# A change to a kernel

A Trainium2 kernel in raw Bass. Each change is traced through the code before it is run; then its result is given, and at the end why.

## The inputs

The reference program's inputs, by name, type and shape:

~~~text
L0_attn_u: float32 [2, 512, 256]
L0_attn_in_proj_kernel: float32 [256, 1288]
L0_attn_conv1d_weight: float32 [768, 4]
L0_attn_conv1d_bias: float32 [768]
L0_attn_dt_bias: float32 [8]
L0_attn_A_log: float32 [8]
L0_attn_D: float32 [8]
L0_attn_norm_weight: float32 [512]
L0_attn_out_proj_kernel: float32 [512, 256]
L0_ffn_in_gamma: float32 [256]
L0_ffn_in_beta: float32 [256]
L0_ffn_agg_w: float32 [256, 256]
L0_ffn_agg_b: float32 [256]
L0_ffn_pn_gamma: float32 [256]
L0_ffn_pn_beta: float32 [256]
L0_ffn_d1_w: float32 [256, 1024]
L0_ffn_d1_b: float32 [1024]
L0_ffn_d2_w: float32 [1024, 256]
L0_ffn_d2_b: float32 [256]
L0_ffn_bc_w: float32 [256, 256]
L0_ffn_bc_b: float32 [256]
L0_ffn_gate_w: float32 [256, 256]
L0_ffn_gate_b: float32 [256]
L0_ffn_out_gamma: float32 [256]
L0_ffn_out_beta: float32 [256]
~~~

## The kernel

This version passes the check below. Parts that the changes do not touch are left out, as marked.

~~~python
from contextlib import ExitStack
import concourse.bass as bass
from concourse import mybir
F32 = mybir.dt.float32
BF16 = mybir.dt.bfloat16
F32R = mybir.dt.float32r
AX = mybir.AxisListType
ALU = mybir.AluOpType
ACT = mybir.ActivationFunctionType
P = 128
def macaron_program(nc: bass.Bass, a, out):
    NB, L, D = a["u"].shape
    KT = D // P
    NT = NB * L // P
    NC = L // P
    DI, CW = a["out_proj"].shape[0], a["conv_w"].shape[1]
# ... lines 17 to 21 left out
    H = a["d1_w"].shape[1]
    HT = H // P
    STEPS = 4
    PAIRS = NT // 2
    LAST = [NC * (b + 1) - 1 for b in range(NB)]
    ORDER = LAST + [i for i in range(NT) if i not in LAST]
    EPS_LN, EPS_FFN = 1e-5, 1e-6
    with ExitStack() as ctx:
        def sb(name, shape, dt=F32):
            return ctx.enter_context(nc.sbuf_tensor(name, shape, dt))
# ... lines 32 to 37 left out
        bank = [x[:, :] for x in banks]
        x_sb = [sb(f"x{n}", [P, NT, D]) for n in range(3)]
# ... lines 40 to 47 left out
        yd = sb("yd", [P, 2, DI])
        ident = sb("ident", [P, P])
        ones = sb("ones", [P, P])
# ... lines 51 to 59 stand in the diff
        w_gate = sb("w_gate", [P, KT, D])
        w_agg = sb("w_agg", [P, KT, D])
        w_bc = sb("w_bc", [P, KT, D])
# ... lines 63 to 69 stand in the diff
        ROWS = [[("in_gamma", KT), ("in_beta", KT), ("agg_b", KT), ("pn_gamma", KT), ("pn_beta", KT)],
                [("d2_b", KT), ("d1_b", HT), ("norm_w", XT), ("conv_b", CT)]]
        row_at, n_rows = {}, [0, 0]
# ... lines 73 to 76 left out
        rows = [yd[0:n_rows[g], 0, g * P:(g + 1) * P] for g in range(2)]
        xl = yd[0:NB * KT, 0, 2 * P:3 * P]
        cols = [sb(f"cols{g}", [P, n_rows[g]]) for g in range(2)]
        def col(name):
            g, at, n = row_at[name]
            return cols[g][:, at:at + n]
# ... lines 83 to 111 left out
        xsq = sb("xsq", [P, KT, NB])
# ... lines 113 to 143 stand in the diff
        usq = flat_cv[:, 2 * DI:3 * DI]
        xc = sb("xc", [P, CT, NB * L])
# ... lines 146 to 152 stand in the diff
            return w[:, q % 2 * n:(q % 2 + 1) * n]
# ... lines 154 to 175 left out
        GT = sb("GT", [P, 2, P])
# ... lines 177 to 182 stand in the diff
        xdt = xw
        S_first = x_sb[0][:, :, :].rearrange("p t n -> p (t n)").rearrange("p (s n) -> p s n", n=DI)
# ... lines 185 to 188 left out
        ld_xl, ld_agg, ld_gate, ld_bc, ld_aff, ld_head, ld_in, ld_conv, ld_out = map(
            sem, "ld_xl ld_agg ld_gate ld_bc ld_aff ld_head ld_in ld_conv ld_out".split())
        ld_rows = [sem(f"ld_rows{g}") for g in range(2)]
        ld_x = [sem(f"ld_x{b}") for b in range(NB)]
        ld_d = [sem(n) for n in ("ld_d1_first", "ld_d1_second", "ld_d2_first", "ld_d2_second")]
        consts_zeroed, consts_done, gamma_ready, beta_ready, out_scaled = map(
            sem, "consts_zeroed consts_done gamma_ready beta_ready out_scaled".split())
        rows_T, cols_ready = map(sem, "rows_T cols_ready".split())
        bn_done, ag_done, ve_done, rstd_done, nb_done, nb_in_done, xn_first, xn_mamba, xn2_done, xnn_done = map(
            sem, "bn_done ag_done ve_done rstd_done nb_done nb_in_done xn_first xn_mamba xn2_done xnn_done".split())
        last_ve_done, last_rstd_done = map(sem, "last_ve_done last_rstd_done".split())
        xnT_ps, xnT_done, gate_ps, sg_done = map(sem, "xnT_ps xnT_done gate_ps sg_done".split())
        w_in_hi, w_in_lo, xnT_hi, xnT_lo = map(sem, "w_in_hi w_in_lo xnT_hi xnT_lo".split())
        xnT2_ps, xnT2_done, gate2_ps, sg2_done = map(sem, "xnT2_ps xnT2_done gate2_ps sg2_done".split())
# ... lines 203 to 221 stand in the diff
        xt_ps, xt_done, xdt_done, xw_done, xD_done, st_ps, Sd_done, S_done = map(
            sem, "xt_ps xt_done xdt_done xw_done xD_done st_ps Sd_done S_done".split())
        y_ps, yoff_ps, yo_done, yd_done, xo_done, u_done, ss_done, se_done, sr_done = map(
# ... lines 225 to 230 left out
        def as_row(v):
            return v.rearrange("(o n) -> o n", o=1)
        def every_partition(v):
            return as_row(v).to_broadcast([P, v.shape[0]])
        def all_of(n):
            return 16 * n
# ... lines 237 to 245 left out
        def offs(p):
            return sum(i % NC > 0 for i in ORDER[:p])
        THOUGHT_AT = NB + 1
# ... lines 249 to 258 stand in the diff
            for b in range(NB):
                sp.dma_start(x_sb[0][:, NC * b:NC * (b + 1), :], x_tiles[:, NC * b:NC * (b + 1), :]).then_inc(ld_x[b], 16)
            sp.dma_start(rows_gate_b, as_row(a["gate_b"]).to_broadcast([2, D])).then_inc(ld_gate, 16)
            sp.dma_start(gam[:, :], every_partition(a["out_gamma"])).then_inc(ld_aff, 16)
            sp.dma_start(bet[:, :], every_partition(a["out_beta"])).then_inc(ld_aff, 16)
            for n, name in enumerate(("dt_bias", "A_log", "D")):
# ... lines 265 to 272 stand in the diff
            for p, i in enumerate(ORDER):
                sp.wait_ge(x_done, NT + p + 1)
                sp.dma_start(out_tiles[:, i, :], x_sb[3][:, i, :]).then_inc(stored, 16)
# ... lines 276 to 284 stand in the diff
                               pattern=[[1, P]], channel_multiplier=-1).then_inc(consts_done, 1)
            pool.affine_select(out=after[:, :], in_=after[:, :], compare_op=ALU.is_gt, fill=0.0, base=0,
                               pattern=[[-1, P]], channel_multiplier=1).then_inc(consts_done, 1)
            def inv_root(dst, src, n):
                return pool.tensor_tensor(dst, src, mhalf[:, 0:1].to_broadcast([P, n]), ALU.pow)
            def ln_rstd(k):
                pool.wait_ge(ve_done, k + 1)
                n = slice(bn_before[k], bn_before[k + 1])
                inv_root(rstd[:, n], ve[:, n], len(LN_TILES[k])).then_inc(rstd_done, 1)
            def thought_rstd(n):
                pool.wait_ge(vs_done, n + 2)
                inv_root(rs[:, :], vs[:, :], NB).then_inc(rs_done, 1)
            def add_beta(x, part):
# ... lines 298 to 323 stand in the diff
                pool.tensor_tensor(o[:, pair, :], o[:, pair, :], xn[:, pair, :], ALU.add).then_inc(o_done, 1)
# ... lines 325 to 364 left out
                pool.tensor_scalar(w_out[:, t, :], w_out[:, t, :], col("norm_w")[:, t:t + 1], None, ALU.mult).then_inc(out_scaled, 1)
# ... lines 366 to 420 left out
            ln_rstd(OUT2 + 2)
# ... lines 422 to 434 stand in the diff
                dst, done = (xnT1, xnT_done) if r == 0 else (xnT[:, 0, :, :], xnT_hi)
                act.activation(dst[:, :, 2 * P * g:2 * P * (g + 1)], bank[n % 2].rearrange("p (t n) -> p t n", t=KT),
                               ACT.Copy).then_inc(done, 1)
            def gate(i):
                act.wait_ge(gate_ps, i + 1)
                act.activation(sg[:, i, :], bank[(2, 3, 6, 7)[i % 4]][:, 0:D], ACT.Tanh, scale=0.5).then_inc(sg_done, 1)
            def gelu(n):
                act.wait_ge(hb_done, NB * (n + 1))
                if n >= 1:
                    act.wait_ge(d2_ps, n)
                act.activation(Hh[:, :, 0, :], hb[:, :, :], ACT.Gelu).then_inc(gelu_done, 1)
# ... lines 446 to 452 left out
            def mid(q):
                act.wait_ge(w_left, 2 * (q + 1))
                act.activation(part(q, 1), w_rest[q], ACT.Copy).then_inc(w_mid, 1)
            def in_hi(t):
                act.wait_ge(ld_in, 16)
                act.activation(w_in[:, 0, t, :], raw_in[:, t, :], ACT.Copy).then_inc(w_in_hi, 1)
            def first_pair(g):
                at = bn_before[g]
                act.wait_ge(nb_in_done, g + 1)
# ... lines 462 to 495 stand in the diff
            for i in range(NC, NT):
                gate(i)
            def normalise_pair(g):
                at = bn_before[MAMBA[g]]
# ... lines 500 to 614 left out
        def _(pe):
# ... lines 616 to 636 left out
            def gate(i):
                if i == 0:
                    pe.wait_ge(ld_gate, all_of(2))
                if i >= 4:
                    pe.wait_ge(sg_done, i - 3)
                pe.wait_ge(xnT_done, i // 2 + 1)
                dst = bank[(2, 3, 6, 7)[i % 4]][:, 0:D]
                for t in range(KT):
                    pe.matmul(dst, xnT1[:, t, i * P:(i + 1) * P], w_gate[:, t, :], start=(t == 0), stop=False)
                if i == 0:
                    pe.wait_ge(ones_r_done, 1)
                    pe.wait_ge(gate_b_done, 2)
                pe.matmul(dst, ones_r[:, :], gate_b_parts[:, :], start=False, stop=True).then_inc(gate_ps, 1)
            def average(at, t, moving):
                return pe.matmul(bank[5][:, at:at + NB], avg[:, :], moving, start=(t == 0), stop=(t == KT - 1))
# ... lines 652 to 668 left out
            def thought_agg(f):
# ... lines 670 to 673 left out
                width = NB + 1 if f == 0 else NB
                for m in range(KT):
                    at = m * (NB + 1)
                    for t in range(KT):
                        last = pe.matmul(bank[4][:, at:at + width], w_agg[:, t, m * P:(m + 1) * P], xg[:, t, 0:width],
# ... lines 679 to 732 stand in the diff
                    for t in range(KT):
# ... lines 734 to 741 stand in the diff
                        for t in range(HT):
                            last = pe.matmul(bank[5][:, AT_DOWN + m * 3 * NB:AT_DOWN + (m + 1) * 3 * NB], w_d2[:, c, t, m * P:(m + 1) * P],
# ... lines 744 to 751 stand in the diff
                    for t in range(KT):
                        last = pe.matmul(bank[4][:, b * D:(b + 1) * D], th_rep[:, t, b, :], w_bc[:, t, :], start=False,
                                         stop=(b == NB - 1 and t == KT - 1))
                last.then_inc(bc_ps, 1)
# ... lines 756 to 777 stand in the diff
            turn(1, 0)
            turn(1, 1)
# ... lines 780 to 979 left out
        def _(dve):
# ... lines 981 to 995 left out
            def without_high(q, at, to):
                dve.wait_ge(w_hi, q + 1)
                if q < KT:
                    dve.scalar_tensor_tensor(out=w_rest[q][:, at:to], in0=raw[q][:, at:to], scalar=col("pn_gamma")[:, q:q + 1],
                                             in1=part(q, 0)[:, at:to], op0=ALU.mult, op1=ALU.subtract).then_inc(w_left, (to - at) // 512)
                else:
                    dve.tensor_tensor(w_rest[q][:, at:to], raw[q][:, at:to], part(q, 0)[:, at:to], ALU.subtract).then_inc(w_left, (to - at) // 512)
            def low(q, at, to):
                dve.wait_ge(w_mid, q + 1)
                dve.tensor_tensor(part(q, 2)[:, at:to], w_rest[q][:, at:to], part(q, 1)[:, at:to], ALU.subtract).then_inc(w_lo, (to - at) // 512)
# ... lines 1006 to 1009 left out
            over_t = lambda v: v.unsqueeze(1).to_broadcast([P, KT, NB])
            agg_out = bank[4][:, 0:KT * (NB + 1)].rearrange("p (t c) -> p t c", t=KT)
            def centring():
                dve.wait_ge(consts_done, 3)
# ... lines 1014 to 1019 stand in the diff
# ... lines 1020 to 1023 left out
                dve.tensor_tensor(xsq[:, :, :], xc_col[:, :, :], xc_col[:, :, :], ALU.mult).then_inc(xl_done, 1)
# ... lines 1025 to 1032 stand in the diff
                dve.tensor_copy(d2b[:, :, 0, :], wide(col("d2_b"))).then_inc(d2b_done, 1)
# ... lines 1034 to 1037 left out
            def first_thought():
                dve.wait_ge(agg_ps, 1)
                dve.tensor_tensor(c0[:, :], agg_out[:, :, NB], col("agg_b"), ALU.add).then_inc(c0_done, 1)
                dve.wait_ge(c0_done, 1)
                dve.wait_ge(rs_done, 1)
# ... lines 1043 to 1121 stand in the diff
                    dve.scalar_tensor_tensor(out=c1b[:, :, b], in0=gW[:, :], scalar=nmrs[:, b:b + 1], in1=c1[:, :], op0=ALU.mult,
# ... lines 1123 to 1131 stand in the diff
                                             op1=ALU.add).then_inc(hb_done, 1)
# ... lines 1133 to 1139 stand in the diff
                dve.wait_ge(d2_ps, n + 1)
                dve.tensor_reduce(T[:, :, 0, :], bank[5][:, AT_DOWN:AT_DOWN + KT * 3 * NB].rearrange("p (t c b) -> p t b c", t=KT, c=3),
# ... lines 1142 to 1149 stand in the diff
            def gated(i):
                b = i // NC
                dve.scalar_tensor_tensor(out=o[:, i, :], in0=sg[:, i, :], scalar=1.0, in1=bank[4][:, b * D:(b + 1) * D],
                                         op0=ALU.add, op1=ALU.mult).then_inc(ob_done, 1)
            def out_centred(k):
                for n, i in enumerate(LN_TILES[k]):
                    dve.scalar_tensor_tensor(out=o[:, i, :], in0=o[:, i, :], scalar=mv[:, bn_before[k] + n, 0:1], in1=gam[:, :],
                                             op0=ALU.subtract, op1=ALU.mult).then_inc(og_done, 1)
            def out_added(f, before, k):
# ... lines 1159 to 1165 stand in the diff
            tiles_of = lambda t: lambda n, i: t[:, i, :]
            x = x_sb[0]
            def first_bn(i):
                dve.wait_ge(ld_x[i // NC], 16)
                dve.bn_stats(bn[:, i, :], x[:, i, :]).then_inc(bn_done, 1)
            def first_ve(g):
                for i in PAIR[g]:
                    dve.wait_ge(bn_done, i + 1)
                    dve.bn_aggr(mv[:, i, :], bn[:, i, :]).then_inc(ag_done, 1)
                dve.wait_ge(ag_done, 2 * g + 2)
                dve.tensor_scalar(ve[:, 2 * g:2 * g + 2], mv[:, 2 * g:2 * g + 2, 1], EPS_LN, None, ALU.add).then_inc(ve_done, 1)
            def first_bias(g):
                dve.wait_ge(rstd_done, g + 1)
                dve.scalar_tensor_tensor(out=nb_in[:, 2 * g:2 * g + 2], in0=mv[:, 2 * g:2 * g + 2, 0], scalar=-1.0, in1=rstd[:, 2 * g:2 * g + 2],
                                         op0=ALU.mult, op1=ALU.mult).then_inc(nb_in_done, 1)
# ... lines 1181 to 1252 stand in the diff
                    dve.wait_ge(sg_done, i + 1)
# ... lines 1254 to 1259 left out
            def mamba_bias(g):
                at = bn_before[MAMBA[g]]
# ... lines 1262 to 1264 left out
            dve.wait_ge(gamma_ready, 1)
# ... lines 1266 to 1271 stand in the diff
            out_stats(1)
# ... lines 1273 to 1413 left out
            for p in range(NT):
# ... lines 1415 to 1421 stand in the diff
                    masked(p + 1)
# ... lines 1423 to 1456 left out
                    dve.tensor_tensor(xg[:, :, 0:NB], bank[5][:, AT_IN:AT_IN + KT * NB].rearrange("p (t b) -> p t b", t=KT), wide(col("in_gamma")),
                                      ALU.mult).then_inc(xg_done, 1)
# ... lines 1459 to 1513 left out
~~~

## The check

Each version is built for the chip and then run in the instruction-level simulator with its race detector on. The run must end, and the outputs must be finite and agree with the reference within bounds. A version can fail by a data race, a semaphore race, a deadlock, NaN or inf, wrong values, a read of memory that it has not written, or a refusal by the build. The simulator fills memory that was never written with NaN and refuses most reads of bytes that still belong to an earlier tile.

## Change 1, to the kernel above

~~~diff
--- before.py
+++ after.py
@@ -51,9 +51,8 @@
         avg = sb("avg", [P, P])
         tri = sb("tri", [P, P])
         after_r = sb("after_r", [P, P], F32R)
-        ones_r = sb("ones_r", [2, P], F32R)
+        ones_r = sb("ones_r", [P, P], F32R)
         mhalf = sb("mhalf", [P, 1])
-        half_row = sb("half_row", [1, P])
         NI = a["in_proj"].shape[1]
         w_in = sb("w_in", [P, 2, KT, NI], F32R)
         w_out = sb("w_out", [P, XT, D])
@@ -63,7 +62,7 @@
         w_d1 = sb("w_d1", [P, 3, KT, H], BF16)
         w_d2 = sb("w_d2", [P, 3, HT, D], BF16)
         conv_w = sb("conv_w", [P, CT, CW])
-        gate_b_parts = sb("gate_b_parts", [2, D], F32R)
+        gate_b_parts = sb("gate_b_parts", [P, D], F32R)
         gam = sb("gam", [P, D])
         bet = sb("bet", [P, D])
         head_par = sb("head_par", [P, 3, NH])
@@ -113,31 +112,28 @@
         xg = sb("xg", [P, KT, NB + 1])
         c0 = sb("c0", [P, KT])
         th = sb("th", [P, NB, KT, NB])
-        tg = sb("tg", [P, KT, NB + 2])
-        dc = sb("dc", [P, KT, NB])
-        dcb = sb("dcb", [P, KT, NB])
-        sq = sb("sq", [P, KT, NB])
-        T = sb("T", [P, KT, 4, NB])
+        T = sb("T", [P, KT, 7, NB])
         Hh = sb("Hh", [P, HT, 3, NB])
         d2b = sb("d2b", [P, KT, 3, NB])
         def high(t):
             return t.bitcast(BF16)[:, :, :, 1::2]
         T_high, H_high, d2b_high = high(T[:, :, :, :]), high(Hh[:, :, :, :]), high(d2b[:, :, :, :])
         ident_b = sb("ident_b", [P, P], BF16)
-        centre = sb("centre", [P, 2, P], BF16)
+        centre = sb("centre", [P, 3, P], BF16)
         mu = sb("mu", [P, 2, NB])
         m2 = sb("m2", [P, NB])
-        dmean = sb("dmean", [P, NB])
+        moments = sb("moments", [P, 2, NB])
         vs = sb("vs", [P, NB])
         rs = sb("rs", [P, NB])
         nmrs = sb("nmrs", [P, NB])
         gW = sb("gW", [P, HT])
         c1 = sb("c1", [P, HT])
+        c1_half = sb("c1_half", [P, HT])
         c1b = sb("c1b", [P, HT, NB])
         hs = sb("hs", [P, HT, NB])
         hb = sb("hb", [P, HT, NB])
         warm = sb("warm", [P, 1])
-        row_bc_b = sb("row_bc_b", [1, NB, D])
+        bc_b_parts = sb("bc_b_parts", [P, D], F32R)
         cv = sb("cv", [P, 3, L])
         flat_cv = cv[:, :, :].rearrange("p t n -> p (t n)")
         uT = flat_cv[:, 0:2 * DI].rearrange("p (s t n) -> p s t n", s=2, n=P)
@@ -146,7 +142,7 @@
         flat_xc = xc[:, :, :].rearrange("p t n -> p (t n)")
         raw = [flat_xc[:, q * KT * H // 2:(q + 1) * KT * H // 2] for q in range(4)]
         xnT1 = flat_xc[:, 2 * KT * H:2 * KT * H + KT * NT * P].rearrange("p (t n) -> p t n", t=KT)
-        AT_IN, AT_MEAN, AT_VAR, AT_DOWN = 0, 8, 12, 32
+        AT_IN, AT_MEAN, AT_VAR, AT_DOWN, HW = 0, 8, 24, 32, 8
         def part(q, c):
             w = (w_d1, w_d2)[q // 2][:, c, :, :].rearrange("p t n -> p (t n)")
             n = KT * H // 2
@@ -177,6 +173,8 @@
         Bt = sb("Bt", [P, 2, P])
         after = GT[:, 0, :]
         rows_gate_b = Bt[0:2, :, :].rearrange("o a p -> o (a p)")
+        rows_bc_b = yd[0:2, 1, 0:D]
+        bc_b_low = yd[0:2, 1, D:2 * D]
         xt = sb("xt", [P, NT, DI])
         w_rest = [xt[:, 2 * q:2 * q + 2, :].rearrange("p t n -> p (t n)") for q in range(4)]
         xw = sb("xw", [P, 2, DI])
@@ -203,19 +201,19 @@
         w_hi, w_left, w_mid, w_lo = map(sem, "w_hi w_left w_mid w_lo".split())
         centre_done, d2b_done, warm_done = map(sem, "centre_done d2b_done warm_done".split())
         xl_ps, xl_done, beta_in_done, xg_done = map(sem, "xl_ps xl_done beta_in_done xg_done".split())
-        last_ps, last_done, agg_ps, c0_done, th0_done, tg_done, mean0_ps, mu_done, dc_done, dcb_done, sq0_done, var0_ps = map(
-            sem, "last_ps last_done agg_ps c0_done th0_done tg_done mean0_ps mu_done dc_done dcb_done sq0_done var0_ps".split())
-        th_done, sq_done, t_left, t_lo, mean_ps, m2_done, vs_done, rs_done, nmrs_done, c1b_done = map(
-            sem, "th_done sq_done t_left t_lo mean_ps m2_done vs_done rs_done nmrs_done c1b_done".split())
-        gW_done, c1_done, h_ps, hs_done, hb_done, gelu_done, h_left, h_lo = map(
-            sem, "gW_done c1_done h_ps hs_done hb_done gelu_done h_left h_lo".split())
-        d2_ps, rep_done, bc_ps = map(sem, "d2_ps rep_done bc_ps".split())
-        ob_done, o_done, og_done, xb_done, x_done = map(sem, "ob_done o_done og_done xb_done x_done".split())
+        last_ps, agg_ps, c0_done, th0_done, mean0_ps, mu_done = map(
+            sem, "last_ps agg_ps c0_done th0_done mean0_ps mu_done".split())
+        th_done, sq_done, sq_left, sq_lo, t_left, t_lo, mean_ps, moments_done, m2_done, vs_done, rs_done, nmrs_done, c1b_done = map(
+            sem, "th_done sq_done sq_left sq_lo t_left t_lo mean_ps moments_done m2_done vs_done rs_done nmrs_done c1b_done".split())
+        c1_ps, gW_done, c1_done, h_ps, hs_done, hb_done, gelu_done, h_left, h_lo = map(
+            sem, "c1_ps gW_done c1_done h_ps hs_done hb_done gelu_done h_left h_lo".split())
+        d2_ps, rep_done, bc_ps, bc_b_done = map(sem, "d2_ps rep_done bc_ps bc_b_done".split())
+        ob_done, o_done, og_done, xb_first, xb_done, x_done = map(sem, "ob_done o_done og_done xb_first xb_done x_done".split())
         dt_ps, dt_v, dt_n, dt_e, dt_l, dt_done, ea_done, dA_done, cs_ps, cs_done, rest_done, exps_done, wd_done = map(
             sem, "dt_ps dt_v dt_n dt_e dt_l dt_done ea_done dA_done cs_ps cs_done rest_done exps_done wd_done".split())
         proj_ps, tap0_done, conv_done, xc_done, z_ps, sz_done = map(
             sem, "proj_ps tap0_done conv_done xc_done z_ps sz_done".split())
-        ones_r_done, gate_b_done = map(sem, "ones_r_done gate_b_done".split())
+        ones_r_done, gate_b_done, rows_zeroed = map(sem, "ones_r_done gate_b_done rows_zeroed".split())
         after_done, dA_hi, dA_lo, R_lo_first, R_lo_done = map(sem, "after_done dA_hi dA_lo R_lo_first R_lo_done".split())
         R_done, seg_ready, E_done, M_done, G_ps, GT_done, Bt_ps, Bt_done = map(
             sem, "R_done seg_ready E_done M_done G_ps GT_done Bt_ps Bt_done".split())
@@ -249,10 +247,15 @@
         STEP_AT = {THOUGHT_AT + 1 + s: s for s in range(STEPS)}
         @block.sync
         def _(sp):
+            def load_rows(g, names):
+                for name in names:
+                    _, at, n = row_at[name]
+                    sp.dma_start(rows[g][at:at + n, :], a[name].rearrange("(t p) -> t p", p=P)).then_inc(ld_rows[g], 16)
             for b in range(NB):
                 sp.dma_start(xl[b * KT:(b + 1) * KT, :], a["u"][b, L - 1, :].rearrange("(t p) -> t p", p=P)).then_inc(ld_xl, 16)
-            for t in range(KT):
-                sp.dma_start(raw[t], a["d1_w"][t * P:(t + 1) * P, :]).then_inc(ld_d[t], 16)
+            load_rows(0, ("in_gamma", "in_beta", "agg_b"))
+            sp.dma_start(w_agg[:, :, :], a["agg_w"].rearrange("(t p) n -> p t n", p=P)).then_inc(ld_agg, 16)
+            load_rows(1, ("d2_b", "d1_b", "norm_w", "conv_b"))
             for h in range(2):
                 rows_of = a["d2_w"][h * H // 2:(h + 1) * H // 2, :]
                 sp.dma_start(raw[2 + h].rearrange("p (t n) -> p t n", n=D), rows_of.rearrange("(t p) n -> p t n", p=P)).then_inc(ld_d[2 + h], 16)
@@ -265,8 +268,7 @@
                 sp.dma_start(head_par[:, n, :], every_partition(a[name])).then_inc(ld_head, 16)
             sp.dma_start(conv_w[:, :, :], a["conv_w"].rearrange("(t p) k -> p t k", p=P)).then_inc(ld_conv, 16)
             sp.dma_start(w_gate[:, :, :], a["gate_w"].rearrange("(t p) n -> p t n", p=P)).then_inc(ld_gate, 16)
-            for b in range(NB):
-                sp.dma_start(row_bc_b[:, b, :], as_row(a["bc_b"])).then_inc(ld_bc, 16)
+            sp.dma_start(rows_bc_b, as_row(a["bc_b"]).to_broadcast([2, D])).then_inc(ld_bc, 16)
             sp.dma_start(w_bc[:, :, :], a["bc_w"].rearrange("(t p) n -> p t n", p=P)).then_inc(ld_bc, 16)
             sp.dma_start(raw_in, a["in_proj"].rearrange("(t p) n -> p t n", p=P)).then_inc(ld_in, 16)
             sp.dma_start(w_out[:, :, :], a["out_proj"].rearrange("(t p) n -> p t n", p=P)).then_inc(ld_out, 16)
@@ -276,9 +278,12 @@
             sp.wait_ge(stored, all_of(NT))
         @block.gpsimd
         def _(pool):
-            for t, v in ((ident, 0.0), (ones, 1.0), (avg, 1.0 / D), (tri, 1.0), (after, 1.0), (mhalf, -0.5), (half_row, 0.5)):
+            for t, v in ((ident, 0.0), (ones, 1.0), (avg, 1.0 / D), (tri, 1.0), (after, 1.0), (mhalf, -0.5)):
                 pool.memset(t[:, :], v).then_inc(consts_zeroed, 1)
-            pool.wait_ge(consts_zeroed, 7)
+            pool.memset(gate_b_parts[:, :].bitcast(F32), 0.0).then_inc(rows_zeroed, 1)
+            pool.memset(bc_b_parts[:, :].bitcast(F32), 0.0).then_inc(rows_zeroed, 1)
+            pool.memset(T[:, :, 3, :], 1.0).then_inc(rows_zeroed, 1)
+            pool.wait_ge(consts_zeroed, 6)
             pool.affine_select(out=ident[:, :], in_=ident[:, :], compare_op=ALU.not_equal, fill=1.0, base=0,
                                pattern=[[-1, P]], channel_multiplier=1).then_inc(consts_done, 1)
             pool.affine_select(out=tri[:, :], in_=tri[:, :], compare_op=ALU.is_ge, fill=0.0, base=0,
@@ -298,26 +303,18 @@
                 pool.wait_ge(beta_ready, 1)
                 pool.tensor_tensor(x[:, part, :], x[:, part, :],
                                    bet[:, :].unsqueeze(1).to_broadcast([P, part.stop - part.start, D]), ALU.add).then_inc(xb_done, 1)
-            def pair_beta(g):
-                pool.wait_ge(xn_first, 2 * g + 2)
-                add_beta(x_sb[0], slice(2 * g, 2 * g + 2))
             pool.wait_ge(consts_done, 3)
+            pool.wait_ge(vs_done, 1)
             pool.wait_ge(vs_done, 1)
             inv_root(rs[:, :], vs[:, :], NB).then_inc(rs_done, 1)
             thought_rstd(0)
             thought_rstd(1)
+            ln_rstd(0)
             thought_rstd(2)
-            ln_rstd(0)
-            pool.wait_ge(h_lo, 2)
-            pair_beta(0)
+            ln_rstd(1)
             thought_rstd(3)
-            ln_rstd(1)
             ln_rstd(2)
-            pool.wait_ge(h_lo, 3)
-            pair_beta(1)
             ln_rstd(3)
-            pair_beta(2)
-            pair_beta(3)
             def add_xn(g):
                 pair = slice(2 * g, 2 * g + 2)
                 pool.wait_ge(ob_done, 2 * g + 2)
@@ -422,13 +419,11 @@
             ln_rstd(OUT2 + 3)
         @block.scalar
         def _(act):
-            def load_rows(g):
-                for name, n in ROWS[g]:
-                    at = row_at[name][1]
-                    act.dma_start(rows[g][at:at + n, :], a[name].rearrange("(t p) -> t p", p=P)).then_inc(ld_rows[g], 16)
-            load_rows(0)
-            act.dma_start(w_agg[:, :, :], a["agg_w"].rearrange("(t p) n -> p t n", p=P)).then_inc(ld_agg, 16)
-            load_rows(1)
+            for name in ("pn_gamma", "pn_beta"):
+                _, at, n = row_at[name]
+                act.dma_start(rows[0][at:at + n, :], a[name].rearrange("(t p) -> t p", p=P)).then_inc(ld_rows[0], 16)
+            for t in range(KT):
+                act.dma_start(raw[t], a["d1_w"][t * P:(t + 1) * P, :]).then_inc(ld_d[t], 16)
             def turn(r, g):
                 n = PAIRS * r + g
                 act.wait_ge(xnT_ps, n + 1)
@@ -462,34 +457,34 @@
                 for n, i in enumerate(PAIR[g]):
                     act.activation(xn[:, i, :], x_sb[0][:, i, :], ACT.Identity, bias=nb_in[:, i:i + 1], scale=rstd[:, at + n:at + n + 1])\
                        .then_inc(xn_first, 1)
-            act.wait_ge(consts_zeroed, 7)
+            act.wait_ge(consts_zeroed, 6)
             act.activation(warm[:, :], mhalf[:, :], ACT.Gelu).then_inc(warm_done, 1)
+            act.wait_ge(consts_done, 3)
+            act.activation(after_r[:, :], after[:, :], ACT.Copy).then_inc(after_done, 1)
+            act.activation(ones_r[:, :], ones[:, :], ACT.Copy).then_inc(ones_r_done, 1)
             hi(0)
             hi(1)
             hi(2)
             mid(0)
+            mid(1)
             hi(3)
-            mid(1)
-            gelu(0)
             mid(2)
             mid(3)
+            gelu(0)
+            in_hi(0)
             gelu(1)
-            in_hi(0)
+            first_pair(0)
             in_hi(1)
             gelu(2)
-            act.wait_ge(consts_done, 3)
-            act.activation(after_r[:, :], after[:, :], ACT.Copy).then_inc(after_done, 1)
-            act.activation(ones_r[:, :], ones[0:2, :], ACT.Copy).then_inc(ones_r_done, 1)
-            first_pair(0)
-            gelu(3)
             turn(0, 0)
             first_pair(1)
+            gelu(3)
             gate(0)
-            turn(0, 1)
             first_pair(2)
             gate(1)
+            turn(0, 1)
+            first_pair(3)
             gate(2)
-            first_pair(3)
             gate(3)
             turn(0, 2)
             turn(0, 3)
@@ -679,54 +674,38 @@
                                          start=(t == 0), stop=(t == KT - 1))
                 last.then_inc(agg_ps, 1)
             def first_mean(f):
-                pe.wait_ge(th0_done, NB if f == 0 else NB + 1)
+                pe.wait_ge(th0_done, NB + f)
                 for t in range(KT):
                     last = average(AT_MEAN, t, th[:, f, t, :])
                 last.then_inc(mean0_ps, 1)
-            def up_whole():
-                pe.wait_ge(tg_done, 2)
-                for q in range(KT):
-                    pe.wait_ge(ld_d[q], 16)
+            def bias_of_hidden(t):
+                pe.wait_ge(ld_d[t], 16)
+                pe.wait_ge(cols_ready, 1)
                 for m in range(HT):
-                    if m == HT // 2:
-                        pe.wait_ge(sq0_done, 1)
-                        for t in range(KT):
-                            last = average(AT_VAR, t, sq[:, t, :])
-                        last.then_inc(var0_ps, 1)
-                    at = m * (NB + 2)
-                    for t in range(KT):
-                        last = pe.matmul(bank[4][:, at:at + NB + 2], raw[t][:, m * P:(m + 1) * P], tg[:, t, :],
-                                         start=(t == 0), stop=(t == KT - 1))
-                last.then_inc(h_ps, 1)
-            def down_whole():
-                pe.wait_ge(gelu_done, 1)
-                for q in (2, 3):
-                    pe.wait_ge(ld_d[q], 16)
-                half = HT // 2
-                for m in range(KT):
-                    for t in range(HT):
-                        at = t % half * D + m * P
-                        last = pe.matmul(bank[5][:, AT_DOWN + m * NB:AT_DOWN + (m + 1) * NB], raw[2 + t // half][:, at:at + P], Hh[:, t, 0, :],
-                                         start=(t == 0), stop=(t == HT - 1))
-                last.then_inc(d2_ps, 1)
+                    last = pe.matmul(bank[6][:, t * HT + m:t * HT + m + 1], raw[t][:, m * P:(m + 1) * P], col("pn_beta")[:, t:t + 1],
+                                     start=True, stop=True)
+                last.then_inc(c1_ps, 1)
             def up(f, s):
                 n = STEPS * f + s
-                pe.wait_ge(sq_done, n)
+                pe.wait_ge(sq_lo, n + 1)
+                if n == 0:
+                    pe.wait_ge(centre_done, 4)
+                    pe.wait_ge(rows_zeroed, 3)
                 for t in range(KT):
-                    last = pe.matmul(bank[5][:, AT_MEAN:AT_MEAN + 2 * NB], avg[:, :], T[:, t, 0::3, :], start=(t == 0), stop=(t == KT - 1))
+                    last = pe.matmul(bank[5][:, AT_MEAN:AT_MEAN + 7 * NB], centre[:, 2, :], T_high[:, t, :, :], start=(t == 0), stop=(t == KT - 1))
                 last.then_inc(mean_ps, 1)
-                pe.wait_ge(t_lo, n)
-                if n == 1:
+                if n == 0:
                     pe.wait_ge(w_lo, 2 * KT)
-                    pe.wait_ge(centre_done, 3)
                     pe.wait_ge(d2b_done, 3)
+                    pe.wait_ge(c0_done, 1)
+                width = 4 if n == 0 else 3
                 for m in range(HT):
                     for c in range(3):
                         for t in range(KT):
-                            last = pe.matmul(bank[4][:, m * 3 * NB:(m + 1) * 3 * NB], w_d1[:, c, t, m * P:(m + 1) * P], T_high[:, t, 0:3, :],
+                            last = pe.matmul(bank[4][:, m * HW:m * HW + width * NB], w_d1[:, c, t, m * P:(m + 1) * P], T_high[:, t, 0:width, :],
                                              start=(c == 0 and t == 0), stop=(c == 2 and t == KT - 1))
                 last.then_inc(h_ps, 1)
-                pe.wait_ge(vs_done, n + 2)
+                pe.wait_ge(moments_done, n + 1)
                 both = bank[5][:, AT_DOWN:AT_DOWN + KT * 3 * NB]
                 pe.matmul(both, ident_b[:, :], d2b_high[:, :, :, :], start=True, stop=False)
                 for m in range(KT):
@@ -734,8 +713,8 @@
                         pe.matmul(both[:, m * 3 * NB:(m + 1) * 3 * NB], centre[:, 0 if t == m else 1, :], T_high[:, t, 0:3, :], start=False, stop=False)
             def down(f, s):
                 n = STEPS * f + s
-                pe.wait_ge(h_lo, n)
-                if n == 1:
+                pe.wait_ge(h_lo, n + 1)
+                if n == 0:
                     pe.wait_ge(w_lo, 8)
                 for m in range(KT):
                     for c in range(3):
@@ -744,8 +723,9 @@
                                              H_high[:, t, :, :], start=False, stop=(m == KT - 1 and c == 2 and t == HT - 1))
                 last.then_inc(d2_ps, 1)
             def spread_bias(f):
-                pe.wait_ge(ld_bc, all_of(NB + 1))
-                pe.matmul(bank[4], half_row[:, :], row_bc_b[:, :, :].rearrange("o b n -> o (b n)"), start=True, stop=False)
+                pe.wait_ge(ld_bc, all_of(2))
+                pe.wait_ge(bc_b_done, 3)
+                pe.matmul(bank[4], ones_r[:, :], bc_b_parts[:, :].unsqueeze(1).to_broadcast([P, NB, D]), start=True, stop=False)
             def spread(f):
                 pe.wait_ge(rep_done, NB * (f + 1))
                 for b in range(NB):
@@ -756,22 +736,23 @@
             last_in()
             thought_agg(0)
             turn_rows(1)
+            bias_of_hidden(0)
             first_mean(0)
-            up_whole()
-            down_whole()
-            for s in range(1, STEPS):
+            bias_of_hidden(1)
+            for s in range(STEPS):
                 up(0, s)
+                if s == 2:
+                    turn(0, 0)
                 if s == 3:
-                    turn(0, 0)
+                    gate(0)
                 down(0, s)
-            gate(0)
             spread_bias(0)
             spread(0)
+            gate(1)
             turn(0, 1)
-            gate(1)
             gate(2)
+            gate(3)
             turn(0, 2)
-            gate(3)
             turn(0, 3)
             for i in range(NC, NT):
                 gate(i)
@@ -1014,6 +995,7 @@
                 dve.tensor_copy(ident_b[:, :], ident[:, :]).then_inc(centre_done, 1)
                 dve.tensor_tensor(centre[:, 0, :], ident[:, :], avg[:, :], ALU.subtract).then_inc(centre_done, 1)
                 dve.tensor_scalar(centre[:, 1, :], avg[:, :], -1.0, None, ALU.mult).then_inc(centre_done, 1)
+                dve.tensor_copy(centre[:, 2, :], avg[:, :]).then_inc(centre_done, 1)
             def last_columns():
                 dve.wait_ge(xl_ps, 1)
                 dve.tensor_copy(xcol[:, :, :], bank[5][:, AT_IN:AT_IN + NB * KT].rearrange("p (b t) -> p t b", b=NB)).then_inc(xl_done, 1)
@@ -1025,8 +1007,6 @@
                 columns(0)
                 dve.tensor_tensor(xg[:, :, 0:NB], xc_col[:, :, :], wide(col("in_gamma")), ALU.mult).then_inc(xg_done, 1)
                 dve.tensor_copy(xg[:, :, NB:NB + 1], col("in_beta").unsqueeze(2)).then_inc(beta_in_done, 1)
-                at = row_at["pn_gamma"][1]
-                dve.tensor_copy(tg[:, :, NB:NB + 2], cols[0][:, at:at + 2 * KT].rearrange("p (c t) -> p t c", c=2)).then_inc(tg_done, 1)
                 dve.wait_ge(xl_ps, 3)
                 dve.tensor_scalar(vs[:, :], bank[5][:, AT_VAR:AT_VAR + NB], 1.0 + EPS_FFN, EPS_LN * EPS_FFN, ALU.mult, ALU.add).then_inc(vs_done, 1)
             def d2_bias():
@@ -1043,79 +1023,53 @@
                 for b in range(NB):
                     dve.scalar_tensor_tensor(out=th[:, 0, :, b], in0=agg_out[:, :, b], scalar=rs[:, b:b + 1], in1=c0[:, :], op0=ALU.mult,
                                              op1=ALU.add).then_inc(th0_done, 1)
-                dve.wait_ge(th0_done, NB)
-                dve.tensor_tensor(tg[:, :, 0:NB], th[:, 0, :, :], wide(col("pn_gamma")), ALU.mult).then_inc(tg_done, 1)
-            def first_moments():
-                dve.wait_ge(mean0_ps, 1)
-                mean = bank[5][:, AT_MEAN:AT_MEAN + NB]
-                dve.tensor_tensor(dc[:, :, :], th[:, 0, :, :], over_t(mean), ALU.subtract).then_inc(dc_done, 1)
-                dve.tensor_copy(mu[:, 0, :], mean).then_inc(mu_done, 1)
-                dve.wait_ge(dc_done, 1)
-                dve.tensor_tensor(sq[:, :, :], dc[:, :, :], dc[:, :, :], ALU.mult).then_inc(sq0_done, 1)
-                dve.tensor_tensor(dcb[:, :, :], dc[:, :, :], wide(col("d2_b")), ALU.add).then_inc(dcb_done, 1)
-            def first_variance():
-                dve.wait_ge(var0_ps, 1)
-                dve.tensor_scalar(vs[:, :], bank[5][:, AT_VAR:AT_VAR + NB], EPS_FFN, None, ALU.add).then_inc(vs_done, 1)
-            def first_hidden():
-                dve.wait_ge(mu_done, 1)
-                dve.wait_ge(rs_done, 2)
-                dve.scalar_tensor_tensor(out=nmrs[:, :], in0=mu[:, 0, :], scalar=-1.0, in1=rs[:, :], op0=ALU.mult, op1=ALU.mult).then_inc(nmrs_done, 1)
-                dve.wait_ge(h_ps, 1)
-                hidden = bank[4][:, 0:HT * (NB + 2)].rearrange("p (m j) -> p m j", m=HT)
-                dve.tensor_tensor(c1[:, :], hidden[:, :, NB + 1], col("d1_b"), ALU.add).then_inc(c1_done, 1)
-                dve.tensor_copy(gW[:, :], hidden[:, :, NB]).then_inc(gW_done, 1)
+            def hidden_bias():
+                dve.wait_ge(c1_ps, 2)
+                dve.tensor_tensor(c1_half[:, :], bank[6][:, 0:HT], col("d1_b"), ALU.add).then_inc(c1_done, 1)
                 dve.wait_ge(c1_done, 1)
-                dve.wait_ge(nmrs_done, 1)
-                for b in range(NB):
-                    dve.scalar_tensor_tensor(out=c1b[:, :, b], in0=hidden[:, :, NB], scalar=nmrs[:, b:b + 1], in1=c1[:, :], op0=ALU.mult,
-                                             op1=ALU.add).then_inc(c1b_done, 1)
-                for b in range(NB):
-                    dve.wait_ge(c1b_done, b + 1)
-                    dve.scalar_tensor_tensor(out=hb[:, :, b], in0=hidden[:, :, b], scalar=rs[:, b:b + 1], in1=c1b[:, :, b], op0=ALU.mult,
-                                             op1=ALU.add).then_inc(hb_done, 1)
-            def first_end():
-                dve.wait_ge(d2_ps, 1)
-                dve.wait_ge(dcb_done, 1)
-                dve.tensor_tensor(T[:, :, 0, :], bank[5][:, AT_DOWN:AT_DOWN + KT * NB].rearrange("p (t b) -> p t b", t=KT), dcb[:, :, :],
-                                  ALU.add).then_inc(th_done, 1)
+                dve.tensor_tensor(c1[:, :], bank[6][:, HT:2 * HT], c1_half[:, :], ALU.add).then_inc(c1_done, 1)
             def second_thought():
                 dve.wait_ge(agg_ps, 2)
                 dve.tensor_tensor(th[:, 1, :, :], agg_out[:, :, 0:NB], wide(c0[:, :]), ALU.add).then_inc(th0_done, 1)
-            def second_centred():
-                dve.wait_ge(mean0_ps, 2)
+            def thought_centred(f):
+                dve.wait_ge(mean0_ps, f + 1)
                 mean = bank[5][:, AT_MEAN:AT_MEAN + NB]
-                dve.tensor_tensor(T[:, :, 0, :], th[:, 1, :, :], over_t(mean), ALU.subtract).then_inc(th_done, 1)
+                dve.tensor_tensor(T[:, :, 0, :], th[:, f, :, :], over_t(mean), ALU.subtract).then_inc(th_done, 1)
                 dve.tensor_copy(mu[:, 0, :], mean).then_inc(mu_done, 1)
             def thoughts(f, s):
-                return s if f == 0 else STEPS + 1 + s
-            def means(f, s):
-                return s if f == 0 else STEPS + 1 + s
+                return (STEPS + 1) * f + s + 1
             def step_parts(f, s):
                 n = STEPS * f + s
                 now = T[:, :, 0, :]
                 dve.wait_ge(th_done, thoughts(f, s))
-                dve.tensor_tensor(T[:, :, 3, :], now, now, ALU.mult).then_inc(sq_done, 1)
                 dve.tensor_tensor(T[:, :, 1, :], now, T_high[:, :, 0, :], ALU.subtract).then_inc(t_left, 1)
-                dve.wait_ge(t_left, n)
+                dve.tensor_tensor(T[:, :, 4, :], now, now, ALU.mult).then_inc(sq_done, 1)
+                dve.wait_ge(t_left, n + 1)
                 dve.tensor_tensor(T[:, :, 2, :], T[:, :, 1, :], T_high[:, :, 1, :], ALU.subtract).then_inc(t_lo, 1)
+                dve.wait_ge(sq_done, n + 1)
+                dve.tensor_tensor(T[:, :, 5, :], T[:, :, 4, :], T_high[:, :, 4, :], ALU.subtract).then_inc(sq_left, 1)
+                dve.wait_ge(sq_left, n + 1)
+                dve.tensor_tensor(T[:, :, 6, :], T[:, :, 5, :], T_high[:, :, 5, :], ALU.subtract).then_inc(sq_lo, 1)
             def step_mean(f, s):
                 n = STEPS * f + s
-                mean, squares = bank[5][:, AT_MEAN:AT_MEAN + NB], bank[5][:, AT_MEAN + NB:AT_MEAN + 2 * NB]
-                dve.wait_ge(mean_ps, n)
-                dve.tensor_copy(dmean[:, :], mean).then_inc(m2_done, 1)
-                k = means(f, s)
-                dve.wait_ge(mu_done, k)
-                new = (s if f == 0 else s + 1) % 2
-                dve.tensor_tensor(mu[:, new, :], mean, mu[:, 1 - new, :], ALU.add).then_inc(mu_done, 1)
-                dve.wait_ge(m2_done, 2 * n - 1)
-                dve.tensor_tensor(m2[:, :], mean, dmean[:, :], ALU.mult).then_inc(m2_done, 1)
-                dve.wait_ge(m2_done, 2 * n)
-                dve.scalar_tensor_tensor(out=vs[:, :], in0=squares, scalar=EPS_FFN, in1=m2[:, :], op0=ALU.add,
+                sums = bank[5][:, AT_MEAN:AT_MEAN + 2 * HW].rearrange("p (k r) -> p k r", k=2)[:, :, 0:3 * NB]
+                dve.wait_ge(mean_ps, n + 1)
+                dve.tensor_reduce(moments[:, :, :], sums.rearrange("p k (c b) -> p k b c", c=3), AX.X, ALU.add).then_inc(moments_done, 1)
+                dve.wait_ge(moments_done, n + 1)
+                dve.tensor_tensor(m2[:, :], moments[:, 0, :], moments[:, 0, :], ALU.mult).then_inc(m2_done, 1)
+                dve.wait_ge(mu_done, thoughts(f, s))
+                dve.tensor_tensor(mu[:, (s + 1) % 2, :], moments[:, 0, :], mu[:, s % 2, :], ALU.add).then_inc(mu_done, 1)
+                dve.wait_ge(m2_done, n + 1)
+                dve.scalar_tensor_tensor(out=vs[:, :], in0=moments[:, 1, :], scalar=EPS_FFN, in1=m2[:, :], op0=ALU.add,
                                          op1=ALU.subtract).then_inc(vs_done, 1)
             def step_scale(n):
                 dve.wait_ge(rs_done, n + 2)
-                dve.scalar_tensor_tensor(out=nmrs[:, :], in0=dmean[:, :], scalar=-1.0, in1=rs[:, :], op0=ALU.mult,
+                dve.scalar_tensor_tensor(out=nmrs[:, :], in0=moments[:, 0, :], scalar=-1.0, in1=rs[:, :], op0=ALU.mult,
                                          op1=ALU.mult).then_inc(nmrs_done, 1)
+                if n == 0:
+                    dve.wait_ge(h_ps, 1)
+                    dve.tensor_copy(gW[:, :], bank[4][:, 0:HT * HW].rearrange("p (m r) -> p m r", m=HT)[:, :, 3 * NB]).then_inc(gW_done, 1)
+                    dve.wait_ge(c1_done, 2)
                 dve.wait_ge(nmrs_done, n + 1)
                 dve.wait_ge(gW_done, 1)
                 for b in range(NB):
@@ -1123,9 +1077,9 @@
                                              op1=ALU.add).then_inc(c1b_done, 1)
             def step_hidden(n):
                 dve.wait_ge(h_ps, n + 1)
-                dve.tensor_reduce(hs[:, :, :], bank[4][:, 0:HT * 3 * NB].rearrange("p (m c j) -> p m j c", m=HT, c=3), AX.X, ALU.add)\
-                   .then_inc(hs_done, 1)
-                dve.wait_ge(hs_done, n)
+                hidden = bank[4][:, 0:HT * HW].rearrange("p (m r) -> p m r", m=HT)[:, :, 0:3 * NB]
+                dve.tensor_reduce(hs[:, :, :], hidden.rearrange("p m (c j) -> p m j c", c=3), AX.X, ALU.add).then_inc(hs_done, 1)
+                dve.wait_ge(hs_done, n + 1)
                 for b in range(NB):
                     dve.wait_ge(c1b_done, NB * n + b + 1)
                     dve.scalar_tensor_tensor(out=hb[:, :, b], in0=hs[:, :, b], scalar=rs[:, b:b + 1], in1=c1b[:, :, b], op0=ALU.mult,
@@ -1133,7 +1087,7 @@
             def step_gelu(n):
                 dve.wait_ge(gelu_done, n + 1)
                 dve.tensor_tensor(Hh[:, :, 1, :], Hh[:, :, 0, :], H_high[:, :, 0, :], ALU.subtract).then_inc(h_left, 1)
-                dve.wait_ge(h_left, n)
+                dve.wait_ge(h_left, n + 1)
                 dve.tensor_tensor(Hh[:, :, 2, :], Hh[:, :, 1, :], H_high[:, :, 1, :], ALU.subtract).then_inc(h_lo, 1)
             def step_end(f, s):
                 n = STEPS * f + s
@@ -1142,8 +1096,8 @@
                                   AX.X, ALU.add).then_inc(th_done, 1)
             def repeat_thought(f):
                 dve.wait_ge(th_done, thoughts(f, STEPS))
-                dve.wait_ge(mu_done, means(f, STEPS))
-                mean = mu[:, (STEPS - 1 if f == 0 else STEPS) % 2, :]
+                dve.wait_ge(mu_done, thoughts(f, STEPS))
+                mean = mu[:, STEPS % 2, :]
                 for b in range(NB):
                     dve.tensor_scalar(th_rep[:, :, b, :], T[:, :, 0, b].unsqueeze(2).to_broadcast([P, KT, P]), mean[:, b:b + 1], 0.5,
                                       ALU.add, ALU.mult).then_inc(rep_done, 1)
@@ -1159,7 +1113,7 @@
                 dve.wait_ge(rstd_done, k + 1)
                 for n, i in enumerate(LN_TILES[k]):
                     dve.wait_ge(og_done, NT * f + before + n + 1)
-                    dve.wait_ge(xb_done, before // 2 + 1 if f == 0 else PAIRS + before + n + 1)
+                    dve.wait_ge(*((xb_first, i + 1) if f == 0 else (xb_done, before + n + 1)))
                     at = bn_before[k] + n
                     dve.scalar_tensor_tensor(out=x_sb[2 * f + 1][:, i, :], in0=o[:, i, :], scalar=rstd[:, at:at + 1],
                                              in1=x_sb[2 * f][:, i, :], op0=ALU.mult, op1=ALU.add).then_inc(x_done, 1)
@@ -1181,72 +1135,92 @@
             def low_in(t):
                 dve.wait_ge(w_in_hi, t + 1)
                 dve.tensor_tensor(w_in[:, 1, t, :], raw_in[:, t, :], w_in[:, 0, t, :].bitcast(F32), ALU.subtract).then_inc(w_in_lo, 1)
+            def tile_beta(i):
+                dve.wait_ge(beta_ready, 1)
+                dve.wait_ge(xn_first, i + 1)
+                dve.tensor_tensor(x[:, i, :], x[:, i, :], bet[:, :], ALU.add).then_inc(xb_first, 1)
+            def gate_bias():
+                dve.wait_ge(ld_gate, 16)
+                dve.wait_ge(consts_done, 3)
+                dve.wait_ge(rows_zeroed, 1)
+                dve.tensor_scalar(gate_b_parts[0:2, :], rows_gate_b, -1.0, None, ALU.mult).then_inc(gate_b_done, 1)
+                dve.wait_ge(gate_b_done, 1)
+                dve.scalar_tensor_tensor(out=gate_b_parts[0:2, :], in0=gate_b_parts[0:2, :].bitcast(F32), scalar=after[0:2, 0:1],
+                                         in1=rows_gate_b, op0=ALU.mult, op1=ALU.add).then_inc(gate_b_done, 1)
+            def broadcast_bias():
+                dve.wait_ge(ld_bc, 16)
+                dve.wait_ge(rows_zeroed, 2)
+                dve.tensor_scalar(bc_b_low, rows_bc_b, 0.5, None, ALU.mult).then_inc(bc_b_done, 1)
+                dve.tensor_scalar(bc_b_parts[0:2, :], rows_bc_b, -0.5, None, ALU.mult).then_inc(bc_b_done, 1)
+                dve.wait_ge(bc_b_done, 2)
+                dve.scalar_tensor_tensor(out=bc_b_parts[0:2, :], in0=bc_b_parts[0:2, :].bitcast(F32), scalar=after[0:2, 0:1],
+                                         in1=bc_b_low, op0=ALU.mult, op1=ALU.add).then_inc(bc_b_done, 1)
             centring()
             last_columns()
             columns(1)
             d2_bias()
-            without_high(0, 0, 512)
             first_thought()
-            without_high(0, 512, 1024)
-            first_moments()
+            without_high(0, 0, 1024)
             without_high(1, 0, 1024)
-            first_variance()
-            low(0, 0, 512)
-            first_hidden()
-            low(0, 512, 1024)
+            low(0, 0, 1024)
             low(1, 0, 1024)
+            thought_centred(0)
+            step_parts(0, 0)
             without_high(2, 0, 1024)
-            first_end()
+            step_mean(0, 0)
+            without_high(3, 0, 1024)
+            hidden_bias()
+            low(2, 0, 512)
+            step_scale(0)
+            step_hidden(0)
+            low(2, 512, 1024)
+            low(3, 0, 512)
+            step_gelu(0)
+            low(3, 512, 1024)
+            first_bn(0)
+            first_bn(1)
+            step_end(0, 0)
             step_parts(0, 1)
-            without_high(3, 0, 512)
             step_mean(0, 1)
-            without_high(3, 512, 1024)
+            first_ve(0)
             step_scale(1)
             step_hidden(1)
-            low(2, 0, 512)
+            first_bias(0)
+            first_bn(2)
             step_gelu(1)
-            low(2, 512, 1024)
-            low(3, 0, 1024)
-            first_bn(0)
-            first_bn(1)
-            first_ve(0)
+            first_bn(3)
+            first_ve(1)
+            gate_bias()
             step_end(0, 1)
             step_parts(0, 2)
             step_mean(0, 2)
-            first_bn(2)
+            first_bn(4)
             step_scale(2)
             step_hidden(2)
-            first_bn(3)
+            first_bias(1)
+            first_bn(5)
             step_gelu(2)
-            first_bias(0)
-            first_ve(1)
-            first_bn(4)
-            dve.wait_ge(ld_gate, all_of(2))
-            dve.wait_ge(consts_done, 3)
-            dve.tensor_scalar(gate_b_parts[:, :], rows_gate_b, -1.0, None, ALU.mult).then_inc(gate_b_done, 1)
-            dve.wait_ge(gate_b_done, 1)
-            dve.scalar_tensor_tensor(out=gate_b_parts[:, :], in0=gate_b_parts[:, :].bitcast(F32), scalar=after[0:2, 0:1],
-                                     in1=rows_gate_b, op0=ALU.mult, op1=ALU.add).then_inc(gate_b_done, 1)
-            dve.wait_ge(ld_aff, all_of(2))
-            dve.tensor_scalar(bet[:, :], bet[:, :], 0.5, None, ALU.mult).then_inc(beta_ready, 1)
+            broadcast_bias()
+            first_ve(2)
             step_end(0, 2)
             step_parts(0, 3)
             step_mean(0, 3)
-            first_bn(5)
+            first_bn(6)
             step_scale(3)
             step_hidden(3)
-            first_ve(2)
+            first_bias(2)
+            first_bn(7)
             step_gelu(3)
-            first_bias(1)
-            first_bias(2)
-            first_bn(6)
-            first_bn(7)
+            first_ve(3)
+            dve.wait_ge(ld_aff, all_of(2))
+            dve.tensor_scalar(bet[:, :], bet[:, :], 0.5, None, ALU.mult).then_inc(beta_ready, 1)
+            dve.tensor_scalar(gam[:, :], gam[:, :], 0.5, None, ALU.mult).then_inc(gamma_ready, 1)
             step_end(0, 3)
             repeat_thought(0)
-            first_ve(3)
             first_bias(3)
-            dve.tensor_scalar(gam[:, :], gam[:, :], 0.5, None, ALU.mult).then_inc(gamma_ready, 1)
             low_in(0)
+            for i in range(NC):
+                tile_beta(i)
             dve.wait_ge(bc_ps, 1)
             def gated_pair(g):
                 for i in PAIR[g]:
@@ -1266,6 +1240,8 @@
             gated_pair(0)
             gated_pair(1)
             low_in(1)
+            for i in range(NC, NT):
+                tile_beta(i)
             out_stats(0)
             gated_pair(2)
             out_centred(OUT1[0])
@@ -1415,7 +1391,7 @@
                 i, j = ORDER[p], p % 2
                 step = STEP_AT.get(p)
                 if step == 0:
-                    second_centred()
+                    thought_centred(1)
                 if step is not None:
                     step_parts(1, step)
                 if p + 1 < NT:
~~~

### Trace

1. The hunks in order.
 - Tensors: `ones_r` and `gate_b_parts` grow to P rows. `half_row`, `tg`, `dc`, `dcb`, `sq`, `dmean`, `row_bc_b` go. `T` has 7 rows, `centre` 3. `moments`, `c1_half`, `bc_b_parts` are new.
 - Offsets: `AT_VAR` 12 to 24, `HW = 8`. `rows_bc_b` and `bc_b_low` alias `yd[0:2, 1, :]`.
 - Semaphores: `sq_left, sq_lo, moments_done, c1_ps, bc_b_done, xb_first, rows_zeroed` are new; several are removed.
 - sync: row loads and `w_agg` move here; one broadcast `rows_bc_b` load counts on `ld_bc`, followed by `w_bc`.
 - gpsimd: three new memsets, `consts_zeroed` 6, `pair_beta` removed, new rstd order.
 - scalar: two row loads and the d1 loads; new order of hi, mid, gelu, pair, turn, gate.
 - tensor: `bias_of_hidden` on bank 6; step 0 uses the split path; `spread_bias` uses `ones_r`.
 - vector: `hidden_bias`, `thought_centred`, `tile_beta`, `gate_bias`, `broadcast_bias`, new counts and order.

2. Shapes. `low(0, 0, 1024)` over `KT * H // 2` columns, four gate banks and `PAIRS` of 4 fit NB=2, KT=2, D=256, H=1024, HT=8, NT=8. Bank 5 holds means at 8..21 (`7 * NB` = 14), variance at 24..25, down at 32..43. These do not overlap. Bank 4 hidden uses 8 times 8 = 64 columns. Bank 6 uses 16.

3. Are the moments read from the right columns? `T_high[:, t, :, :]` gives rows 0..2 thought, 3 ones, 4..6 squares, two columns each. `sums` has k=0 at 0..5 and k=1 at 8..13 of the range, so rows 0..2 and 4..6. Columns 22 and 23 of bank 5 are cut off by `0:3 * NB`. 1/256 is a power of two, exact in BF16. The count and the values close.

4. Who writes row 3 of `T`? `pool.memset(T[:, :, 3, :], 1.0)` is the third increment of `rows_zeroed`; PE waits `rows_zeroed, 3` at n=0. The high half of 1.0 is 1.0, so hidden column `3 * NB` is the sum of the gamma-scaled weights, which is `gW`. `c1` adds both KT partial products and `d1_b` after `c1_ps, 2`. Closed.

5. Do the counts agree? `th_done`: `thought_centred(0)` makes 1, and each `step_end` adds one, so `thoughts(0, s)` = s+1. After four steps it is 5, and `thought_centred(1)` makes 6 = `thoughts(1, 0)`. `mu_done` runs the same way; step 3 writes `mu[:, 0]`, and `repeat_thought` reads `STEPS % 2` = 0. `vs_done` is 1 from the columns and n+2 after step n, as `thought_rstd(n)` waits. These hold.

6. Can bank 5 or 4 be overwritten while being read? `up` writes the means after `sq_lo, n + 1`, which follows the previous `step_end` on Vector. The down group starts after `moments_done, n + 1`, which is the completion of the only bank 5 read in `step_mean`. Bank 4 at n=0 is written after `sq_lo`, which depends on `th0_done` through `first_mean(0)`, hence on the aggregate reads. Bank 6 is reused by `gate(2)`, after `down(0, 0)` has waited for h_lo, itself behind `c1_done, 2`. Closed for the printed users; the bank of `turn_rows` is left out.

7. Is there a cycle? PE `up(0, 0)` needs `w_lo` 4: low(0) and low(1) give 2 each, before `thought_centred(0)`. `mid(2)` needs `w_left` 6 and `hi(3)` comes before it; `without_high(3)` gets `w_hi` 4. `down(0, 0)` needs `w_lo` 8, reached by `low(3, 512, 1024)` before `step_end(0, 0)`. `gelu(1)` needs `step_hidden(1)`, which precedes `first_bias(0)`; `first_pair(0)` follows. PE `turn(0, 0)` in step 2 needs that pair, and ACT `gelu(2)` needs only `h_ps` 3, issued before the turn. `gate(0)` in step 3 needs `gate_bias`, placed in step 1. `first_pair(3)` needs `first_bias(3)`, which needs `down(0, 3)`, issued on PE before `gate(1)`. No cycle appears.

8. Are the bias parts right? `after[0, 0]` is 0 and `after[1, 0]` is 1, so row 0 is the rounded half bias and row 1 is the remainder. Rows 2 and up are zero from the memsets, guarded by `rows_zeroed` 1 and 2 and in turn by `gate_b_done, 2` and `bc_b_done, 3`. With `ones_r` over P rows the product is 0.5 times the bias. The values are sound once the loaded rows have landed.

9. Have they landed? The loads on sync are
 `sp.dma_start(rows_gate_b, ...).then_inc(ld_gate, 16)` and later
 `sp.dma_start(w_gate[:, :, :], ...).then_inc(ld_gate, 16)`, with no wait on sync between them. The old reader had `dve.wait_ge(ld_gate, all_of(2))`, 32, the complete sum. The new `gate_bias` has `dve.wait_ge(ld_gate, 16)`.
 The page "DMA: Bandwidth & Descriptors" of the Trainium skill says that a DMA counts in increments from engines finishing independently, that two DMAs in flight on one semaphore can pass a wait with a mixture, and that one queue does not give completion order. Here 16 can be made of some increments of the small row load and some of `w_gate`. So different increments can meet the wait.

10. Does something else order it? `gate_bias` also waits `consts_done, 3` and `rows_zeroed, 1`, both counted by gpsimd. None of the earlier Vector waits names the gate row load, and `ld_x` completion does not cover a DMA issued after it. Nothing printed holds `w_gate` back until the Vector wait has passed. The suspicion stands.

11. The same shape appears in `broadcast_bias`: `dve.wait_ge(ld_bc, 16)`, while `rows_bc_b` and `w_bc` are issued back to back, each adding 16 to `ld_bc`. PE's `all_of(2)` in `spread_bias` is a complete sum and is fine. `ld_aff` keeps `all_of(2)`, and `ld_in` with 16 has one printed producer. `ld_rows[0]` is now fed from two queues; its waits are left out.

12. Remaining places. `tile_beta(i)` waits `xn_first, i + 1`, so the ACT read of tile i is finished, and `out_added` waits `xb_first, i + 1`; `xb_done` now counts from zero for the second pass. `yd` slot 1 is used by `broadcast_bias` long before the Mamba part. The doubled `vs_done, 1` wait is harmless.

13. Weighing. Arithmetic, banks and order hold where printed. The two waits for 16 on semaphores with two unordered DMA producers do not: `ld_gate` in `gate_bias` is met first, `ld_bc` second. The ambiguity of the wait is there on every schedule. The forecast is a semaphore race at `dve.wait_ge(ld_gate, 16)`.

Verdict before the run: it fails with a semaphore race (chance of passing: 10 in 100).

### Result

The version failed with a semaphore race.

~~~text
SemaphoreRace: DVE (I-2570) waits for semaphore $102 ld_gate >= 16, which can be met by SP (I-66) (incremented it to 16) and also by SP (I-73) (incremented it to 32): on hardware the wait may pass after either.
~~~

## Trying a fix

Step 9 found it. SP (I-66) and SP (I-73) are the `rows_gate_b` and `w_gate` loads, reaching 16 and 32 on `ld_gate`; DVE (I-2570) is the 16-wait in `gate_bias`. Step 11's `ld_bc` wait has the same slip. Both need `all_of(2)`, the complete sum.

~~~diff
--- before.py
+++ after.py
@@ -1141,5 +1141,5 @@
                 dve.tensor_tensor(x[:, i, :], x[:, i, :], bet[:, :], ALU.add).then_inc(xb_first, 1)
             def gate_bias():
-                dve.wait_ge(ld_gate, 16)
+                dve.wait_ge(ld_gate, all_of(2))
                 dve.wait_ge(consts_done, 3)
                 dve.wait_ge(rows_zeroed, 1)
@@ -1149,5 +1149,5 @@
                                          in1=rows_gate_b, op0=ALU.mult, op1=ALU.add).then_inc(gate_b_done, 1)
             def broadcast_bias():
-                dve.wait_ge(ld_bc, 16)
+                dve.wait_ge(ld_bc, all_of(2))
                 dve.wait_ge(rows_zeroed, 2)
                 dve.tensor_scalar(bc_b_low, rows_bc_b, 0.5, None, ALU.mult).then_inc(bc_b_done, 1)
~~~

Each semaphore has two printed loads of 16, so 32 can be met only when both have landed, including the small row. The SP queue waits for nothing before the four loads in the printed lines, so the larger counts should add no cycle. The remaining risk is a second fault that this message hid, for instance in bank 6, in the `yd` aliases or in the `ld_rows` waits, whose lines are partly left out. Chance of passing: 77 in 100.

The patched version passed the check.

The run confirms that no fault shows once both waits are raised; it was not run on a chip. The `ld_bc` hunk was never tested alone. The patch cures the fault with more order than needed: `gate_bias` and `broadcast_bias` now also wait for `w_gate` and `w_bc`, which they do not read. "Both need `all_of(2)`" is too strong: a semaphore of its own for each row load would also do.

## Why change 1 failed

An increment that a wait does not count is safe when it is ordered after the wait, or after the increments that the wait counted. The second load's increments are ordered after neither. The ground is the Trainium skill's page "DMA: Bandwidth & Descriptors": an intermediate count does not tell which bytes have landed. Before the change, waiting for the whole sum protected the read of `rows_gate_b`.

The trace in hindsight. Step 9 decided it, and step 11 found the same shape at `ld_bc`; the patched version waits for `all_of(2)` at both places.

Step 7 is inexact in saying that ACT `gelu(2)` needs only `h_ps` 3: it also waits for `d2_ps, 2`, and the `hb_done` that it waits for rests on `rs_done` as well. Neither depends on the turn, so the step's conclusion stands. Step 8 is inexact for `gate_b_parts`: there the factor is -1.0, so row 0 is the rounded whole bias and the product is the bias itself; the half holds for `bc_b_parts` only. This does not touch the verdict.

Steps 6 and 11 left open the bank of `turn_rows` and the waits on `ld_rows[0]`. The patched version, which differs from the failing one only in the two waits, settles both for the checker.

To carry over. When a change lowers a wait on a DMA semaphore to start sooner, look at every DMA that increments it. Each increment that the wait does not count is safe when it is ordered after the wait or after the increments that it counts. Where one is not, raise the threshold to count that DMA too, or give the load a semaphore of its own.
